# A change to a kernel

A Trainium2 kernel in raw Bass. Each change is traced through the code before it is run; then its result is given, and at the end why.

## The inputs

The reference program's inputs, by name, type and shape:

~~~text
x: float32 [16, 256, 256]
ctx_1024: float32 [16, 256, 256]
g_xattn: float32 [1]
g_ffn: float32 [1]
L0_xattn_W_kv: float32 [512, 256]
L0_xattn_b_kv: float32 [512]
L0_xattn_W_out: float32 [256, 256]
L0_xattn_b_out: float32 [256]
L0_ffn_gate_w: float32 [8, 256]
L0_ffn_w1: float32 [8, 256, 1024]
L0_ffn_w2: float32 [8, 1024, 256]
~~~

## The kernel

This version passes the check below. Parts that the changes do not touch are left out, as marked.

~~~python
from contextlib import ExitStack
import concourse.bass as bass
from concourse import mybir
def flamingo_gated_block_kernel(nc, x, ctx_in, g_xattn, g_ffn, W_kv, b_kv, W_out, b_out, gate_w, w1, w2, out):
    fp32 = mybir.dt.float32
    bf16 = mybir.dt.bfloat16
    f32r = mybir.dt.float32r
    u32 = mybir.dt.uint32
    ALU = mybir.AluOpType
    ACT = mybir.ActivationFunctionType
    AX = mybir.AxisListType
    B, T, D = x.shape
    E, _, F = w1.shape
    P = 128
    H = 16
    DK = D // H
    CAP = 2 * T // E
    G = 4
    BG = B // G
    J = T // P
    TG = BG * J
    DC = D // P
    FC = F // P
    PR = BG // 2
    EARLY, LATE, ROUTING = (10, 11), (12, 12), (4, 12)
    HV, HP = max(LATE), H - min(ROUTING)
    EPS = 1e-5
    Q = 4
    FQ = F // Q
    NT = G * TG
    NE = G * E
    LAG = 3
    XB = 6
    N0 = E + LAG
# ... lines 35 to 37 left out
    routing = lambda s: s % TG == 2 and s > TG
# ... lines 39 to 46 left out
    w1x_d = nc.dram_tensor("w1_parts", [E * Q, P, 2, DC, FQ], fp32).ap()
    xn_d = [nc.dram_tensor(f"xn_scratch{g}", [TG * P, D], fp32).ap() for g in range(G)]
    es = ExitStack()
    with es:
        def sb(name, shape, dt=fp32):
            return es.enter_context(nc.sbuf_tensor(name, shape, dt))
        def sb_overlaid(first, second):
            with nc.sbuf_tensor(*first) as one:
                pass
            return one, sb(*second)
        def sem(name):
            return es.enter_context(nc.semaphore(name))
        def sems(name, k):
            return [sem(f"{name}{i}") for i in range(k)]
# ... lines 61 to 64 left out
        tanh_g = sb("tanh_g", [P, 2])
# ... lines 66 to 85 left out
        S = sb("S", [P, H * DK])
# ... lines 87 to 99 left out
        exp_warm = sb("exp_warm", [P, 1])
# ... lines 101 to 113 left out
        work = sb("work", [R0, T])
        top_p = sb("top_p", [R0, CAP])
        top_i = sb("top_i", [R0, CAP], u32)
        lists2 = sb("lists2", [R0, 2, 2, CAP])
        spare = sb("spare", [P, 1])
        ids = sb("ids", [P, 2, PR * E], u32)
        gts = sb("gts", [P, 2, PR * E])
        xg = sb("xg", [P, 2, PR, D])
        xin = sb("xin", [P, 2, 2, DC, BG * CAP], f32r)
        hl, hT = sb_overlaid(("hl", [P, 2, FC, BG * CAP], f32r), ("hT", [P, 2, FC, BG * CAP], fp32))
        w1in, w1s = sb_overlaid(("w1in", [P, Q, 2, DC, FQ], fp32), ("w1s", [P, Q, 2, DC, FQ], f32r))
        w2l, w2s = sb_overlaid(("w2l", [P, 2, FC, D], f32r), ("w2s", [P, 2, FC, D], fp32))
        w1raw = sb("w1raw", [P, 2, Q, DC, FQ])
        w2h = sb("w2h", [P, FC, D], f32r)
        hp0 = sb("hp0", [P, FC, BG * CAP], f32r)
        hh = [hp0[:, :, :], hp1[:, 0:FC * BG * CAP].rearrange("p (f n) -> p f n", f=FC)]
        ys = sb("ys", [P, 2, PR, D])
        bank = [es.enter_context(nc.psum_tensor(f"bank{i}", [P, 512], fp32)) for i in range(8)]
        KV, S0, S1, HB, YB, XT = bank[0:2], bank[2], bank[3], bank[4:6], bank[6], bank[7]
        LB = HB + [YB, XT]
        rest_loaded = sem("rest_loaded")
        setup_loaded, setup_b, gates_loaded, gates_tanh = sem("setup_loaded"), sem("setup_b"), sem("gates_loaded"), sem("gates_tanh")
        ident_ready, consts_ready, base_ready = sem("ident_ready"), sem("consts_ready"), sem("base_ready")
        setup_t, setup_ev = sem("setup_t"), sem("setup_ev")
        bias_rows, bias_step, bias_moved = sem("bias_rows"), sem("bias_step"), sem("bias_moved")
        grec_ready, eps_ready, ve_set, shift_ready = sem("grec_ready"), sem("eps_ready"), sem("ve_set"), sem("shift_ready")
        shift2_ready, mean2_ready = sem("shift2_ready"), sem("mean2_ready")
        x_loaded, c_loaded = sems("x_loaded", XB), sems("c_loaded", 2)
        ctT_psum, ctT_ready, kv_psum, kvs_ready = sem("ctT_psum"), sem("ctT_ready"), sem("kv_psum"), sem("kvs_ready")
        x_step, vex_ready, st_x2, mv_ready, ve_ready, rs_ready = (
            sem("x_step"), sem("vex_ready"), sem("st_x2"), sem("mv_ready"), sem("ve_ready"), sem("rs_ready"))
        q_ready, xn_ready = sem("q_ready"), sem("xn_ready")
        prodv_s, prodp_s, tree_s = sem("prodv_s"), sem("prodp_s"), sem("tree_s")
        Sv_done, Sp_done, mx_done, Sc_ready, E_ready, den_done, rden_done = (
            sem("Sv_done"), sem("Sp_done"), sem("mx_done"), sem("Sc_ready"), sem("E_ready"), sem("den_done"), sem("rden_done"))
        cov_done, cop_done, con_ready = sem("cov_done"), sem("cop_done"), sem("con_ready")
        coT_psum, coT_ready, wo_psum, x2_ready = sem("coT_psum"), sem("coT_ready"), sem("wo_psum"), sem("x2_ready")
        x2_stored, xn_stored = sems("x2_stored", 2), sems("xn_stored", 2)
        xnT_psum, xnT_ready, lg_psum, lg_ready = sem("xnT_psum"), sem("xnT_ready"), sem("lg_psum"), sem("lg_ready")
        gstep, gexp_ready, pr_ready, prT_psum, work_ready, found8, removed8, lists_ready = (
            sem("gstep"), sem("gexp_ready"), sem("pr_ready"), sem("prT_psum"), sem("work_ready"), sem("found8"),
            sem("removed8"), sem("lists_ready"))
        route_psum, ids_ready, gts_ready = sem("route_psum"), sem("ids_ready"), sem("gts_ready")
        xg_loaded, xt_psum, xh_ready, xin_ready = (
            [sems("xg_even", 2), sems("xg_odd", 2)], sem("xt_psum"), sem("xh_ready"), sem("xin_ready"))
        w2h_ready, w2l_ready, hh_ready, hl_ready = sem("w2h_ready"), sem("w2l_ready"), sem("hh_ready"), sem("hl_ready")
        w1_loaded, w2_loaded = sems("w1_loaded", Q), sems("w2_loaded", 2)
        raw_loaded, high_made, low_psum, low_made, parts_stored = (
            [sems("raw_even", Q), sems("raw_odd", Q)], sem("high_made"), sem("low_psum"), sem("low_made"), sems("parts_stored", Q))
        minus_ready = sem("minus_ready")
        h_psum, h_ready, y_psum, y_ready = sem("h_psum"), sem("h_ready"), sem("y_psum"), sem("y_ready")
        added = sems("added", PR)
        block = es.enter_context(nc.Block())
        @block.sync
        def _(sp):
            def load_x(t):
                if t >= XB:
                    sp.wait_ge(x2_ready, t - XB + 1)
                sp.dma_start(xt[:, t % XB, :], x_t[t]).then_inc(x_loaded[t % XB], 16)
            def load_c(t):
                if t >= 2:
                    sp.wait_ge(ctT_psum, t - 1)
                sp.dma_start(ct[:, t % 2, :], c_t[t]).then_inc(c_loaded[t % 2], 16)
            def store_x2(t):
                sp.wait_ge(x2_ready, t + 1)
                sp.dma_start(o_t[t], x2[:, t % 2, :]).then_inc(x2_stored[t % 2], 16)
            def store_xn(t):
                sp.wait_ge(xn_ready, t + 1)
                sp.dma_start(xn_d[t // TG][P * (t % TG):P * (t % TG) + P, :], xn[:, t % 2, :]).then_inc(xn_stored[t % 2], 16)
            def load_w1(n, k):
                if n > 0:
                    sp.wait_ge(h_psum, Q * (n - 1) + k + 1)
                sp.dma_start(w1in[:, k], w1x_d[Q * (n % E) + k]).then_inc(w1_loaded[k], 16)
            def load_raw(e, k):
                if e > 1:
                    sp.wait_ge(low_psum, Q * (e - 2) + k + 1)
                sp.dma_start(w1raw[:, e % 2, k], w1_q[e, k]).then_inc(raw_loaded[e % 2][k], 16)
            def store_parts(e, k):
                sp.wait_ge(low_made, Q * e + k + 1)
                sp.dma_start(w1x_d[Q * e + k], w1s[:, k].bitcast(fp32)).then_inc(parts_stored[k], 16)
            def load_w2(n):
                if n >= 2:
                    sp.wait_ge(y_psum, 2 * (n - 1))
                sp.dma_start(w2s[:, n % 2, :, :], w2_d[n % E]).then_inc(w2_loaded[n % 2], 16)
# ... lines 198 to 269 left out
        def _(pool):
            def share(heads, in0, in1, dst, n_tree, done):
# ... lines 272 to 283 left out
                pool.tensor_tensor(dst.rearrange("p (r b) -> p r b", b=1), src[:, :, 0:1], src[:, :, 1:2], ALU.add).then_inc(done, 1)
            def rsqrt(n):
                if n < NT:
                    pool.wait_ge(vex_ready, n + 1)
                if n >= 3:
                    pool.wait_ge(ve_ready, n - 2)
                if n >= 1:
                    pool.wait_ge(q_ready, min(n, NT))
                if n >= 4:
                    pool.wait_ge(xn_ready, n - 3)
                pool.tensor_tensor(rs[:, :], ve[:, :], neg_half[:, :], ALU.pow).then_inc(rs_ready, 1)
            def scores(t):
                hk = heads(t)[0]
                qi = q[:, t % 2, :].rearrange("p (h d) -> p h d", d=DK)[:, hk:H, :]
                Kv = kvs[:, t % 2, 0:D].rearrange("p (t d) -> p t d", d=DK)
                pool.wait_ge(q_ready, t + 1)
                pool.wait_ge(kvs_ready, t + 1)
                if t > 0:
                    pool.wait_ge(Sc_ready, t)
                share(H - hk, Kv, qi, S[:, hk * DK:H * DK], 2 * t, Sp_done)
            def values(t):
                hc = heads(t)[1]
                Vv = kvs[:, t % 2, D:2 * D].rearrange("p (d t) -> p d t", t=DK)
                Ev = Ex[:, :].rearrange("p (h t) -> p h t", t=DK)[:, hc:H, :]
                pool.wait_ge(E_ready, t + 1)
                if t > 0:
                    pool.wait_ge(con_ready, t)
                share(H - hc, Vv, Ev, co[:, hc * DK:H * DK], 2 * t + 1, cop_done)
            def gather(n):
                g, e = n // E, n % E
                if e == 0:
                    pool.wait_ge(ids_ready, 2 * (g + 1))
                    for stored in xn_stored:
                        pool.wait_ge(stored, 16 * (TG // 2) * (g + 1))
                if n >= 2:
                    pool.wait_ge(xt_psum, n - 1)
                for p in range(PR):
                    pool.indirect_dma_start(out=xg[:, n % 2, p, :], out_offset=None, in_=xn_d[g][:, :],
                                            in_offset=bass.IndirectOffsetOnAxis(ap=ids[:, g % 2, p * E + e:p * E + e + 1], axis=0)
                                            ).then_inc(xg_loaded[n % 2][p], 16)
            def add_rows(n):
                g, e = n // E, n % E
                if e == 0:
                    for stored in x2_stored:
                        pool.wait_ge(stored, 16 * (TG // 2) * (g + 1))
                for p in range(PR):
                    pool.wait_ge(y_ready, 2 * n + p + 1)
                    if n > 0:
                        pool.wait_ge(added[p], 16 * n)
                    pool.indirect_dma_start(out=out_rows[:, :],
                                            out_offset=bass.IndirectOffsetOnAxis(ap=ids[:, g % 2, p * E + e:p * E + e + 1], axis=0),
                                            in_=ys[:, n % 2, p, :], in_offset=None, element_offset=g * TG * P * D,
                                            compute_op=ALU.add).then_inc(added[p], 16)
            def rows_in(s):
                m = s - E - 1
                if m >= 0 and m % E != 0 and m < NE:
                    gather(m)
            def first_rows_in(s):
                m = s - E - 2
                if m >= 0 and m % E == 0 and m < NE:
                    gather(m)
            def rows_out(s):
                if 0 <= s - N0 - 2 < NE:
                    add_rows(s - N0 - 2)
            pool.memset(neg_half[:, :], -0.5).then_inc(consts_ready, 1)
            pool.memset(ident[:, :], 0.0).then_inc(ident_ready, 1)
            pool.wait_ge(ident_ready, 1)
            pool.affine_select(out=ident[:, :], in_=ident[:, :], compare_op=ALU.not_equal, fill=1.0,
                               base=0, pattern=[[-1, P]], channel_multiplier=1).then_inc(ident_ready, 1)
            pool.wait_ge(ident_ready, 2)
            pool.tensor_scalar(minus_ident[:, :], ident[:, :], -1.0, None, ALU.mult).then_inc(minus_ready, 1)
            for beta in range(2):
                for p in range(PR):
                    ins = pool.memset(row_base[:, beta, p:p + 1], float(T * (2 * p + beta)))
            ins.then_inc(base_ready, 1)
            pool.memset(eps[:, :], EPS).then_inc(eps_ready, 1)
            pool.memset(ve[:, :], 1.0).then_inc(ve_set, 1)
            pool.wait_ge(consts_ready, 1)
            pool.wait_ge(ve_set, 1)
            rsqrt(0)
            pool.wait_ge(bias_moved, 3 * 16)
            for s in range(NT):
                scores(s)
                rsqrt(s + 1)
                rows_out(s)
                first_rows_in(s)
                if not routing(s):
                    rows_in(s)
                values(s)
                if routing(s):
                    rows_in(s)
            rsqrt(NT + 1)
            gather(n1 + 1)
            rsqrt(NT + 2)
            add_rows(n1 - 3)
            add_rows(n1 - 2)
            gather(n1 + 2)
            gather(n1 + 3)
            add_rows(n1 - 1)
            add_rows(n1)
            for n in range(n1 + 4, NE):
                gather(n)
# ... lines 386 to 389 left out
        def _(dve):
            def wait_apart(sem, value):
                dve.wait_ge(sem, value)
                dve.memset(spare[:, :], 0.0)
            def products(heads, in0, in1, dst, n, done):
                full = [P, heads, DK, DK]
                in0, in1 = in0.unsqueeze(1).broadcast_to(full), in1.unsqueeze(2).broadcast_to(full)
                pv = prod_v[:, 0:heads * DK * DK].rearrange("p (h a b) -> p h a b", a=DK, b=DK)
                dve.tensor_tensor(pv, in0, in1, ALU.mult).then_inc(prodv_s, 1)
                dve.wait_ge(prodv_s, n + 1)
                dve.tensor_reduce(dst, prod_v[:, 0:heads * DK * DK].rearrange("p (r b) -> p r b", b=DK), axis=AX.X, op=ALU.add).then_inc(done, 1)
            def stats(t):
                dve.wait_ge(x2_ready, t + 1)
                dve.bn_stats(st2[:, :], x2[:, t % 2, :]).then_inc(st_x2, 1)
                wait_apart(st_x2, t + 1)
                dve.bn_aggr(mv2[:, :], st2[:, :]).then_inc(mv_ready, 1)
                dve.wait_ge(mv_ready, t + 1)
                dve.wait_ge(rs_ready, t + 3)
                dve.tensor_scalar(ve[:, 1:2], mv2[:, 1:2], EPS, None, ALU.add).then_inc(ve_ready, 1)
                dve.tensor_scalar(x2_mean[:, t % 2:t % 2 + 1], mv2[:, 0:1], -1.0, None, ALU.mult).then_inc(mean2_ready, 1)
            def residual(t):
                dve.wait_ge(wo_psum, t + 1)
                if t >= 2:
                    dve.wait_ge(x2_stored[t % 2], 16 * (t // 2))
                dve.scalar_tensor_tensor(x2[:, t % 2, :], S0[:, 0:D], tanh_g[:, 0:1], xt[:, t % XB, :],
                                         ALU.mult, ALU.add).then_inc(x2_ready, 1)
            def tile(t):
# ... lines 417 to 419 left out
                Kp = kvp[:, 0:D].rearrange("p (t d) -> p t d", d=DK)
                Vp = kvp[:, D:2 * D].rearrange("p (d t) -> p d t", t=DK)
                qi = q[:, t % 2, :].rearrange("p (h d) -> p h d", d=DK)[:, 0:hk, :]
                Ev = Ex[:, :].rearrange("p (h t) -> p h t", t=DK)
                dve.wait_ge(kvs_ready, t + 1)
                dve.wait_ge(q_ready, t + 1)
                products(hk, Kp, qi, S[:, 0:hk * DK], 2 * t, Sv_done)
                if routing(t):
                    choose_tokens(t // TG - 1)
                dve.wait_ge(Sp_done, t + 1)
                dve.wait_ge(Sv_done, t + 1)
                Sv = S[:, :].rearrange("p (h t) -> p h t", t=DK)
                dve.reduce_max(row_max, Sv, AX.X).then_inc(mx_done, 1)
                dve.wait_ge(mx_done, t + 1)
                if t > 0:
                    dve.wait_ge(E_ready, t)
                dve.tensor_tensor(Sc[:, :].rearrange("p (h t) -> p h t", t=DK), Sv,
                                  row_max.unsqueeze(2).broadcast_to([P, H, DK]), ALU.subtract).then_inc(Sc_ready, 1)
                if t > 0 and not routing(t):
                    residual(t - 1)
                if routing(t):
                    routes(t // TG - 1)
                dve.wait_ge(E_ready, t + 1)
                dve.tensor_reduce(den[:, :], Ev, axis=AX.X, op=ALU.add).then_inc(den_done, 1)
                products(hc, Vp, Ev[:, 0:hc, :], co[:, 0:hc * DK], 2 * t + 1, cov_done)
                if t > 0 and routing(t):
                    residual(t - 1)
                if t > 0:
                    stats(t - 1)
                if 0 <= t - N0 + 1:
                    low_tokens(t - N0 + 1)
                if routing(t + 1):
                    gate_start(t // TG - 1)
                dve.wait_ge(den_done, t + 1)
                dve.reciprocal(row_rec, den[:, :]).then_inc(rden_done, 1)
                dve.wait_ge(rden_done, t + 1)
                dve.wait_ge(cop_done, t + 1)
                dve.wait_ge(cov_done, t + 1)
                if t > 0:
                    dve.wait_ge(coT_psum, t)
                dve.tensor_tensor(con[:, :].rearrange("p (h d) -> p h d", d=DK), co[:, :].rearrange("p (h d) -> p h d", d=DK),
                                  row_rec.unsqueeze(2).broadcast_to([P, H, DK]), ALU.mult).then_inc(con_ready, 1)
            v8 = lambda m: m[:, :, :, :].rearrange("p j b e -> p (j b) e")
            gmx, grec = KV[1][:, 2 * H:2 * H + J * BG], KV[1][:, 3 * H:3 * H + J * BG]
            bc = lambda m: m.unsqueeze(2).broadcast_to([P, J * BG, E])
            def gate_start(g):
                dve.wait_ge(lg_ready, TG * (g + 1))
                dve.reduce_max(gmx, v8(lg), AX.X).then_inc(gstep, 1)
                dve.wait_ge(gstep, 3 * g + 1)
                dve.tensor_tensor(v8(lgs), v8(lg), bc(gmx), ALU.subtract).then_inc(gstep, 1)
            def gate_probs(g):
                dve.wait_ge(gexp_ready, g + 1)
                dve.reduce_sum(gsum[:, :], v8(pe_), AX.X).then_inc(gstep, 1)
                dve.wait_ge(gstep, 3 * g + 3)
                dve.reciprocal(grec, gsum[:, :]).then_inc(grec_ready, 1)
                dve.wait_ge(grec_ready, g + 1)
                dve.tensor_tensor(v8(pr), v8(pe_), bc(grec), ALU.mult).then_inc(pr_ready, 1)
            def take_probs(g):
                dve.wait_ge(prT_psum, g + 1)
                dve.tensor_copy(work[:, :], XT[0:R0, 0:T]).then_inc(work_ready, 1)
                wait_apart(work_ready, g + 1)
                if g > 0:
                    dve.wait_ge(route_psum, g)
            def top_rounds(g, rounds):
                for r in rounds:
                    n = g * (CAP // 8) + r
                    eight = slice(8 * r, 8 * r + 8)
                    dve.max(top_p[:, eight], work[:, :]).then_inc(found8, 1)
                    wait_apart(found8, n + 1)
                    dve.max_index(top_i[:, eight], top_p[:, eight], work[:, :])
                    dve.match_replace(work[:, :], top_p[:, eight], work[:, :], -1.0).then_inc(removed8, 1)
                    wait_apart(removed8, n + 1)
            def lists_out(g):
                for v, src in enumerate((top_i, top_p)):
                    dve.tensor_copy(lists2[:, v], src[:, :].unsqueeze(1).broadcast_to([R0, 2, CAP])).then_inc(lists_ready, 1)
            def choose_tokens(g):
                take_probs(g)
                top_rounds(g, range(CAP // 8))
                lists_out(g)
            def routes(g):
                dve.wait_ge(route_psum, g + 1)
                if g >= 2:
                    for done in added:
                        dve.wait_ge(done, 16 * E * (g - 1))
                lists = XT[:, T:T + 2 * R0].rearrange("q (v p b e) -> q v p b e", v=2, b=2, e=E)
                for beta in range(2):
                    rows = slice(CAP * beta, CAP * (beta + 1))
                    dve.tensor_tensor(ids[rows, g % 2, :].rearrange("q (p e) -> q p e", e=E), lists[rows, 0, :, beta, :],
                                      row_base[rows, beta, :].unsqueeze(2).broadcast_to([CAP, PR, E]), ALU.add).then_inc(ids_ready, 1)
                for beta in range(2):
                    rows = slice(CAP * beta, CAP * (beta + 1))
                    dve.tensor_scalar(gts[rows, g % 2, :].rearrange("q (p e) -> q p e", e=E), lists[rows, 1, :, beta, :],
                                      tanh_g[rows, 1:2], None, ALU.mult).then_inc(gts_ready, 1)
            def low_tokens(n):
                dve.wait_ge(xh_ready, n + 1)
                dve.tensor_tensor(xin[:, n % 2, 1].rearrange("p c n -> p (c n)"), XT[:, :],
                                  xin[:, n % 2, 0].rearrange("p c n -> p (c n)").bitcast(fp32), ALU.subtract).then_inc(xin_ready, 1)
# ... lines 517 to 573 left out
        def _(act):
            def copy(dst, src, done):
                act.activation(dst, src, ACT.Copy).then_inc(done, 1)
            def take_ctT(t):
                act.wait_ge(ctT_psum, t + 1)
                copy(ctT[:, :, :].rearrange("p c t -> p (c t)"), S0[:, 0:D], ctT_ready)
            def take_kv(t):
                act.wait_ge(kv_psum, t + 1)
                if t >= 2:
                    act.wait_ge(cop_done, t - 1)
                copy(kvs[:, t % 2, :], KV[t % 2][:, :], kvs_ready)
            def exponentials(t):
                act.wait_ge(Sc_ready, t + 1)
                if t > 0:
                    act.wait_ge(cov_done, t)
                    act.wait_ge(cop_done, t)
                act.activation(Ex[:, :], Sc[:, :], ACT.Exp, scale=DK ** -0.5).then_inc(E_ready, 1)
            def take_coT(t):
                act.wait_ge(coT_psum, t + 1)
                copy(coT[:, :, :].rearrange("p c t -> p (c t)"), S1[:, 0:D], coT_ready)
            def x_stats(t):
                act.wait_ge(x_loaded[t % XB], 16 * (t // XB) + 16)
                act.activation(x_junk[:, :], xt[:, t % XB, :], ACT.Copy, accum_out=x_sum[:, :]).then_inc(x_step, 1)
                act.wait_ge(x_step, 3 * t + 1)
                act.activation(x_mean[:, t % 2:t % 2 + 1], x_sum[:, :], ACT.Copy, scale=-1.0 / D).then_inc(x_step, 1)
                act.wait_ge(x_step, 3 * t + 2)
                act.activation(x_junk[:, :], xt[:, t % XB, :], ACT.Square, bias=x_mean[:, t % 2:t % 2 + 1],
                               accum_out=x_square[:, :]).then_inc(x_step, 1)
                act.wait_ge(x_step, 3 * t + 3)
                if t > 0:
                    act.wait_ge(rs_ready, t)
                act.activation(ve[:, 0:1], x_square[:, :], ACT.Identity, bias=eps[:, :], scale=1.0 / D).then_inc(vex_ready, 1)
            def make_q(t):
                act.wait_ge(rs_ready, t + 1)
                act.activation(x_shift[:, :], x_mean[:, t % 2:t % 2 + 1], ACT.Copy, scale=rs[:, 0:1]).then_inc(shift_ready, 1)
                act.wait_ge(shift_ready, t + 1)
                if t >= 2:
                    act.wait_ge(Sv_done, t - 1)
                    act.wait_ge(Sp_done, t - 1)
                act.activation(q[:, t % 2, :], xt[:, t % XB, :], ACT.Identity, bias=x_shift[:, :], scale=rs[:, 0:1]).then_inc(q_ready, 1)
            def make_xn(t):
                act.wait_ge(rs_ready, t + 4)
                act.wait_ge(mean2_ready, t + 1)
                act.activation(x2_shift[:, :], x2_mean[:, t % 2:t % 2 + 1], ACT.Copy, scale=rs[:, 1:2]).then_inc(shift2_ready, 1)
                act.wait_ge(shift2_ready, t + 1)
                if t >= 2:
                    act.wait_ge(xnT_psum, t - 1)
                    act.wait_ge(xn_stored[t % 2], 16 * (t // 2))
                act.activation(xn[:, t % 2, :], x2[:, t % 2, :], ACT.Identity, bias=x2_shift[:, :], scale=rs[:, 1:2]).then_inc(xn_ready, 1)
            def take_xnT(t):
                act.wait_ge(xnT_psum, t + 1)
                copy(xnT[:, :, :].rearrange("p c t -> p (c t)"), S1[:, 0:D], xnT_ready)
            def take_logits(t):
                act.wait_ge(lg_psum, t + 1)
                i = t % TG
                copy(lg[:, i % J, i // J, :], S1[:, D:D + E], lg_ready)
            def gate_exp(g):
                act.wait_ge(gstep, 3 * g + 2)
                act.activation(pe_[:, :, :, :].rearrange("p j b e -> p (j b e)"),
                               lgs[:, :, :, :].rearrange("p j b e -> p (j b e)"), ACT.Exp).then_inc(gexp_ready, 1)
            def take_xh(n):
                act.wait_ge(xt_psum, n + 1)
                copy(xin[:, n % 2, 0].rearrange("p c n -> p (c n)"), XT[:, :], xh_ready)
            def gelu(n, k):
                act.wait_ge(h_psum, Q * n + k + 1)
                act.activation(hT[:, n % 2, 2 * k:2 * k + 2, :].rearrange("p f n -> p (f n)"), HB[k % 2][:, :], ACT.Gelu).then_inc(h_ready, 1)
            def take_y(n):
                g, e = n // E, n % E
                act.wait_ge(y_psum, 2 * n + 2)
                if e == 0:
                    act.wait_ge(gts_ready, 2 * (g + 1))
                for p in range(PR):
                    if n >= 2:
                        act.wait_ge(added[p], 16 * (n - 1))
                    act.activation(ys[:, n % 2, p, :], YB[:, D * p:D * (p + 1)], ACT.Copy,
                                   scale=gts[:, g % 2, p * E + e:p * E + e + 1]).then_inc(y_ready, 1)
            def make_high(e, k):
                act.wait_ge(raw_loaded[e % 2][k], 16 * (e // 2 + 1))
                if e > 0:
                    act.wait_ge(parts_stored[k], 16 * e)
                copy(w1s[:, k, 0], w1raw[:, e % 2, k], high_made)
            def take_low(e, k):
                act.wait_ge(low_psum, Q * e + k + 1)
                copy(w1s[:, k, 1], LB[k][:, :].rearrange("p (c f) -> p c f", c=DC), low_made)
# ... lines 658 to 673 left out
            act.wait_ge(gates_loaded, 2 * 16)
            act.activation(tanh_g[:, :], gates[:, :], ACT.Tanh).then_inc(gates_tanh, 1)
            act.wait_ge(eps_ready, 1)
            act.wait_ge(ve_set, 1)
            x_stats(0)
            take_kv(0)
            make_q(0)
            take_ctT(1)
            x_stats(1)
            for s in range(N0 - 1):
                if s > 0:
                    take_coT(s - 1)
                take_kv(s + 1)
                if s < E:
                    make_high(s, 0)
                    make_high(s, 1)
                exponentials(s)
                if s < E:
                    take_low(s, 0)
                    take_low(s, 1)
                make_q(s + 1)
                if s >= 2:
                    make_xn(s - 2)
                if s < E:
                    make_high(s, 2)
                    make_high(s, 3)
                x_stats(s + 2)
                if s >= 2:
                    take_xnT(s - 2)
                if s < E:
                    take_low(s, 2)
                    take_low(s, 3)
                if s >= 2:
                    take_logits(s - 2)
                take_ctT(s + 2)
                if routing(s + 1):
                    gate_exp(s // TG - 1)
            for s in range(N0 - 1, NT):
                n = s - N0
                if n >= 0 and s + 1 < NT:
                    take_ctT(s + 1)
                if 0 <= n < NE:
                    gelu(n, 0)
                    gelu(n, 1)
                if 0 < s <= NT:
                    take_coT(s - 1)
                if n >= 0 and s < NT and not routing(s):
                    act.activation(exp_warm[:, :], tanh_g[:, 0:1], ACT.Exp)
                if s + 1 < NT:
                    take_kv(s + 1)
                if s < NT and not routing(s):
                    exponentials(s)
                if 0 <= n + 1 < NE and not routing(s):
                    take_xh(n + 1)
                if s <= NT + 1:
                    make_xn(s - 2)
                if n >= 0:
                    if s + 2 < NT:
                        x_stats(s + 2)
                    if s <= NT + 1:
                        take_xnT(s - 2)
                if 0 <= n < NE:
                    gelu(n, 2)
                    gelu(n, 3)
                if routing(s) and 0 <= n - 1 < NE:
                    take_y(n - 1)
                if s >= 2 and n < 0:
                    take_xnT(s - 2)
                if s <= NT + 1:
                    take_logits(s - 2)
                if s + 2 < NT and n < 0:
                    x_stats(s + 2)
                if s + 1 < NT:
                    make_q(s + 1)
                if routing(s + 1) and s <= NT + 1:
                    gate_exp(s // TG - 1)
                if s < NT and routing(s):
                    exponentials(s)
                if 0 <= n + 1 < NE and routing(s):
                    take_xh(n + 1)
                if 0 <= n - 1 < NE and not routing(s):
                    take_y(n - 1)
            n = n1 - 1
            gelu(n, 0)
            gelu(n, 1)
            take_coT(NT - 1)
            make_xn(NT - 2)
            take_xh(n + 1)
            take_xnT(NT - 2)
            make_xn(NT - 1)
            take_logits(NT - 2)
            take_xnT(NT - 1)
            gelu(n, 2)
            take_logits(NT - 1)
            gate_exp(gl)
            gelu(n, 3)
            take_y(n - 1)
            gelu(n + 1, 0)
            gelu(n + 1, 1)
            take_xh(n + 2)
            gelu(n + 1, 2)
            take_y(n)
            gelu(n + 1, 3)
            gelu(n + 2, 0)
            gelu(n + 2, 1)
            take_y(n + 1)
            take_xh(n + 3)
            gelu(n + 2, 2)
            gelu(n + 2, 3)
            for n in range(NE - E, NE):
                gelu(n, 0)
                gelu(n, 1)
                if n + 1 < NE:
                    take_xh(n + 1)
                gelu(n, 2)
                gelu(n, 3)
                take_y(n - 1)
            take_y(NE - 1)
        @block.tensor
        def _(pe):
            def transposes(dst, src, n):
                for c in range(n):
                    ins = pe.transpose(dst[:, P * c:P * (c + 1)], src[:, P * c:P * (c + 1)], ident[:, :])
                return ins
            def ctx_transposes(t):
                pe.wait_ge(c_loaded[t % 2], 16 * (t // 2) + 16)
                if 2 <= t <= N0:
                    pe.wait_ge(ctT_ready, t)
                    pe.wait_ge(x2_ready, t - 2)
                elif t > N0:
                    pe.wait_ge(x2_ready, t - 2)
                transposes(S0, ct[:, t % 2, :], DC).then_inc(ctT_psum, 1)
            def project_kv(t):
                pe.wait_ge(ctT_ready, t + 1)
                if t >= 2:
                    pe.wait_ge(cov_done, t - 1)
                for c in range(DC):
                    pe.matmul(KV[t % 2][:, :], ctT[:, c, :], wkvT[:, c, :], start=(c == 0), stop=False)
                if t == 0:
                    pe.wait_ge(bias_step, 5)
                    for k in range(3):
                        ins = pe.matmul(KV[0][:, :], ones_b[0:1, :], bias_pc[0:1, k, 0:2 * D], start=False, stop=(k == 2))
                    ins.then_inc(kv_psum, 1)
                    return
                if t == 1:
                    pe.wait_ge(bias_moved, 3 * 16)
                pe.matmul(KV[t % 2][:, :], ones_b[:, :], bias_b[:, 0:2 * D], start=False, stop=True).then_inc(kv_psum, 1)
            def co_transposes(t):
                pe.wait_ge(con_ready, t + 1)
                if t >= 2:
                    pe.wait_ge(lg_ready, t - 1)
                transposes(S1, con[:, :], DC).then_inc(coT_psum, 1)
            def project_out(t):
                pe.wait_ge(coT_ready, t + 1)
                for c in range(DC):
                    pe.matmul(S0[:, 0:D], coT[:, c, :], woT[:, c, :], start=(c == 0), stop=False)
                pe.matmul(S0[:, 0:D], ones_b[:, :], bias_b[:, 2 * D:3 * D], start=False, stop=True).then_inc(wo_psum, 1)
            def xn_transposes(t):
                pe.wait_ge(xn_ready, t + 1)
                if t == NT - 1:
                    pe.wait_ge(lg_ready, t)
                transposes(S1, xn[:, t % 2, :], DC).then_inc(xnT_psum, 1)
            def logits(t):
                pe.wait_ge(xnT_ready, t + 1)
                for c in range(DC):
                    ins = pe.matmul(S1[:, D:D + E], xnT[:, c, :], gwT[:, c, :], start=(c == 0), stop=(c == DC - 1))
                ins.then_inc(lg_psum, 1)
            def prob_transposes(g):
                pe.wait_ge(pr_ready, g + 1)
                pe.wait_ge(xin_ready, E * g if g < gl else n1 + 1)
                for j in range(J):
                    ins = pe.transpose(XT[0:R0, P * j:P * (j + 1)], pr[:, j, :, :].rearrange("p b e -> p (b e)"), ident[:, :])
                ins.then_inc(prT_psum, 1)
            def route_columns(g):
                pe.wait_ge(lists_ready, 2 * (g + 1))
                pe.wait_ge(xin_ready, E * g)
                for v in range(2):
                    ins = pe.matmul(XT[:, T + R0 * v:T + R0 * (v + 1)], lists2[:, v].rearrange("r b s -> r (b s)"),
                                    ident[0:R0, 0:R0], start=True, stop=True)
                ins.then_inc(route_psum, 1)
            def token_transposes(n):
                if n >= 1:
                    pe.wait_ge(xin_ready, n)
                if n % E == 0:
                    pe.wait_ge(gts_ready, 2 * (n // E + 1))
                if n == NE - E - 1:
                    pe.wait_ge(work_ready, G)
                for p in range(PR):
                    pe.wait_ge(xg_loaded[n % 2][p], 16 * (n // 2 + 1))
                    for c in range(DC):
                        ins = pe.transpose(XT[:, D * c + P * p:D * c + P * (p + 1)], xg[:, n % 2, p, P * c:P * (c + 1)], ident[:, :])
                ins.then_inc(xt_psum, 1)
            def hidden(n, k):
                pe.wait_ge(w1_loaded[k], 16 * (n + 1))
                if k == 0:
                    pe.wait_ge(xin_ready, n + 1)
                if 4 * n + k >= 2:
                    pe.wait_ge(h_ready, 4 * n + k - 1)
                terms = [(c, w, x_) for c in range(DC) for w, x_ in ((0, 0), (0, 1), (1, 0))]
                for f in range(2):
                    for m, (c, w, x_) in enumerate(terms):
                        ins = pe.matmul(HB[k % 2][:, D * f:D * (f + 1)], w1in[:, k, w, c, P * f:P * (f + 1)].bitcast(f32r),
                                        xin[:, n % 2, x_, c, :], start=(m == 0), stop=(m == len(terms) - 1))
                ins.then_inc(h_psum, 1)
            def outputs(n, p):
                last = n >= NE - E
                m = n - (NE - E)
                if p == 0:
                    if last:
                        pe.wait_ge(hl_ready, Q * (m + 1))
                    else:
                        pe.wait_ge(w2_loaded[n % 2], 16 * (n // 2) + 16)
                        pe.wait_ge(h_ready, 4 * n + 4)
                    if n > 0:
                        pe.wait_ge(y_ready, 2 * n)
                cols = slice(P * p, P * (p + 1))
                dst = YB[:, D * p:D * (p + 1)]
                for f in range(FC):
                    if not last:
                        ins = pe.matmul(dst, hT[:, n % 2, f, cols], w2s[:, n % 2, f, :], start=(f == 0), stop=(f == FC - 1))
                        continue
                    if p == 0 and f % (FC // 2) == 0:
                        pe.wait_ge(w2l_ready, 2 * m + f // (FC // 2) + 1)
                    pe.matmul(dst, hh[n % 2][:, f, cols], w2h[:, f, :], start=(f == 0), stop=False)
                    pe.matmul(dst, hh[n % 2][:, f, cols], w2l[:, n % 2, f, :], start=False, stop=False)
                    ins = pe.matmul(dst, hl[:, n % 2, f, cols], w2h[:, f, :], start=False, stop=(f == FC - 1))
                ins.then_inc(y_psum, 1)
            def low_part(e, k):
                pe.wait_ge(high_made, Q * e + k + 1)
                if e > 0:
                    pe.wait_ge(low_made, Q * (e - 1) + k + 1)
                pe.matmul(LB[k][:, :], ident[:, :], w1raw[:, e % 2, k].rearrange("p c f -> p (c f)"), start=True, stop=False)
                pe.matmul(LB[k][:, :], minus_ident[:, :], w1s[:, k, 0].rearrange("p c f -> p (c f)"),
                          start=False, stop=True).then_inc(low_psum, 1)
            pe.wait_ge(ident_ready, 2)
            ctx_transposes(0)
            pe.wait_ge(setup_loaded, 4 * 16)
            for c in range(DC):
                for a in range(4):
                    ins = pe.transpose(bank[4 + 2 * c][:, P * a:P * (a + 1)], wrow[:, a, P * c:P * (c + 1)], ident[:, :])
                ins.then_inc(setup_t, 1)
            pe.wait_ge(rest_loaded, 3 * 16)
            for c in range(DC):
                cols = slice(P * c, P * (c + 1))
                for a in range(2):
                    pe.transpose(bank[5 + 2 * c][:, P * a:P * (a + 1)], wrow[:, 4 + a, cols], ident[:, :])
                pe.transpose(bank[5 + 2 * c][:, D:D + E], gwrow[:, cols], ident[0:E, 0:E]).then_inc(setup_t, 1)
            pe.wait_ge(setup_ev, DC)
            ctx_transposes(1)
            project_kv(0)
            pe.wait_ge(setup_ev, 2 * DC)
            pe.wait_ge(minus_ready, 1)
            for s in range(NT):
                n = s - N0
                if n >= 0 and s + 1 < NT:
                    ctx_transposes(s + 1)
                if 0 <= n < NE:
                    hidden(n, 0)
                    hidden(n, 1)
                if 0 < s <= NT:
                    co_transposes(s - 1)
                if routing(s) and s <= NT + 2:
                    if s // TG == 1:
                        pe.wait_ge(low_made, Q * E)
                    prob_transposes(s // TG - 1)
                if s + 1 < NT:
                    project_kv(s + 1)
                if 0 < s <= NT:
                    project_out(s - 1)
                if not (routing(s) and s <= NT + 2) and 0 <= n + 1 < NE:
                    token_transposes(n + 1)
                if 0 <= n - 1 < NE:
                    outputs(n - 1, 0)
                if n >= 0 and s <= NT + 1:
                    xn_transposes(s - 2)
                if 0 <= n < NE:
                    hidden(n, 2)
                    hidden(n, 3)
                if s < E:
                    for k in range(2):
                        low_part(s, k)
                if 2 <= s < N0 - 1:
                    xn_transposes(s - 2)
                if s < E:
                    for k in range(2, Q):
                        low_part(s, k)
                if 2 <= s < N0 - 1:
                    logits(s - 2)
                if s < N0 - 1:
                    ctx_transposes(s + 2)
                if n >= 0 and s <= NT + 1:
                    logits(s - 2)
                if routing(s) and s <= NT + 2:
                    if 0 <= n - 1 < NE:
                        outputs(n - 1, 1)
                    route_columns(s // TG - 1)
                if s == N0 - 1:
                    xn_transposes(s - 2)
                    logits(s - 2)
                if routing(s) and s <= NT + 2:
                    token_transposes(n + 1)
                elif 0 <= n - 1 < NE:
                    outputs(n - 1, 1)
            n = n1 - 1
            hidden(n, 0)
            hidden(n, 1)
            co_transposes(NT - 1)
            token_transposes(n + 1)
            project_out(NT - 1)
            xn_transposes(NT - 2)
            hidden(n, 2)
            logits(NT - 2)
            outputs(n - 1, 0)
            xn_transposes(NT - 1)
            logits(NT - 1)
            outputs(n - 1, 1)
            hidden(n, 3)
            prob_transposes(gl)
            hidden(n + 1, 0)
            hidden(n + 1, 1)
            token_transposes(n + 2)
            outputs(n, 0)
            outputs(n, 1)
            hidden(n + 1, 2)
            hidden(n + 1, 3)
            route_columns(gl)
            hidden(n + 2, 0)
            hidden(n + 2, 1)
            outputs(n + 1, 0)
            outputs(n + 1, 1)
            token_transposes(n + 3)
            hidden(n + 2, 2)
            hidden(n + 2, 3)
            for n in range(NE - E, NE):
                hidden(n, 0)
                hidden(n, 1)
                if n + 1 < NE:
                    token_transposes(n + 1)
                outputs(n - 1, 0)
                hidden(n, 2)
                hidden(n, 3)
                outputs(n - 1, 1)
            outputs(NE - 1, 0)
            outputs(NE - 1, 1)
_INS = ['x', 'ctx_1024', 'g_xattn', 'g_ffn', 'L0_xattn_W_kv', 'L0_xattn_b_kv', 'L0_xattn_W_out', 'L0_xattn_b_out',
        'L0_ffn_gate_w', 'L0_ffn_w1', 'L0_ffn_w2']
_OUTS = [((16, 256, 256), 'float32')]
def kernel(**inputs):
# ... lines 1022 to 1027 left out
    for name in _INS:
        a = _np.ascontiguousarray(inputs[name])
        arrays[f"in_{name}_dram"] = a
        args.append(nc.dram_tensor(f"in_{name}_dram", a.shape, _mybir.dt.from_np(a.dtype), kind="ExternalInput").ap())
    for i, (shape, dtype) in enumerate(_OUTS):
        dt = _mybir.dt.from_np(_np.dtype(dtype))
        args.append(nc.dram_tensor(f"out_{i}_dram", shape, dt, kind="ExternalOutput").ap())
# ... lines 1035 to 1039 left out
~~~

## The check

Each version is built for the chip and then run in the instruction-level simulator with its race detector on. The run must end, and the outputs must be finite and agree with the reference within bounds. A version can fail by a data race, a semaphore race, a deadlock, NaN or inf, wrong values, a read of memory that it has not written, or a refusal by the build. The simulator fills memory that was never written with NaN and refuses most reads of bytes that still belong to an earlier tile.

## Change 1, to the kernel above

~~~diff
--- before.py
+++ after.py
@@ -363,8 +363,11 @@
             rsqrt(0)
             pool.wait_ge(bias_moved, 3 * 16)
             for s in range(NT):
+                if routing(s):
+                    rsqrt(s + 1)
                 scores(s)
-                rsqrt(s + 1)
+                if not routing(s):
+                    rsqrt(s + 1)
                 rows_out(s)
                 first_rows_in(s)
                 if not routing(s):
@@ -435,15 +438,13 @@
                     dve.wait_ge(E_ready, t)
                 dve.tensor_tensor(Sc[:, :].rearrange("p (h t) -> p h t", t=DK), Sv,
                                   row_max.unsqueeze(2).broadcast_to([P, H, DK]), ALU.subtract).then_inc(Sc_ready, 1)
-                if t > 0 and not routing(t):
+                if t > 0:
                     residual(t - 1)
                 if routing(t):
                     routes(t // TG - 1)
                 dve.wait_ge(E_ready, t + 1)
                 dve.tensor_reduce(den[:, :], Ev, axis=AX.X, op=ALU.add).then_inc(den_done, 1)
                 products(hc, Vp, Ev[:, 0:hc, :], co[:, 0:hc * DK], 2 * t + 1, cov_done)
-                if t > 0 and routing(t):
-                    residual(t - 1)
                 if t > 0:
                     stats(t - 1)
                 if 0 <= t - N0 + 1:
@@ -487,8 +488,9 @@
                     dve.max(top_p[:, eight], work[:, :]).then_inc(found8, 1)
                     wait_apart(found8, n + 1)
                     dve.max_index(top_i[:, eight], top_p[:, eight], work[:, :])
-                    dve.match_replace(work[:, :], top_p[:, eight], work[:, :], -1.0).then_inc(removed8, 1)
-                    wait_apart(removed8, n + 1)
+                    if r < CAP // 8 - 1:
+                        dve.match_replace(work[:, :], top_p[:, eight], work[:, :], -1.0).then_inc(removed8, 1)
+                        wait_apart(removed8, g * (CAP // 8 - 1) + r + 1)
             def lists_out(g):
                 for v, src in enumerate((top_i, top_p)):
                     dve.tensor_copy(lists2[:, v], src[:, :].unsqueeze(1).broadcast_to([R0, 2, CAP])).then_inc(lists_ready, 1)
@@ -710,48 +712,49 @@
                     gate_exp(s // TG - 1)
             for s in range(N0 - 1, NT):
                 n = s - N0
-                if n >= 0 and s + 1 < NT:
+                if routing(s):
+                    if n >= 0:
+                        take_ctT(s + 1)
+                        gelu(n, 0)
+                        gelu(n, 1)
+                    take_coT(s - 1)
+                    take_kv(s + 1)
+                    make_xn(s - 2)
+                    x_stats(s + 2)
+                    take_xnT(s - 2)
+                    if n >= 0:
+                        gelu(n, 2)
+                        gelu(n, 3)
+                    take_logits(s - 2)
+                    make_q(s + 1)
+                    act.activation(exp_warm[:, :], tanh_g[:, 0:1], ACT.Exp)
+                    exponentials(s)
+                    if n >= 1:
+                        take_y(n - 1)
+                    take_xh(n + 1)
+                    continue
+                if s + 1 < NT:
                     take_ctT(s + 1)
-                if 0 <= n < NE:
-                    gelu(n, 0)
-                    gelu(n, 1)
-                if 0 < s <= NT:
-                    take_coT(s - 1)
-                if n >= 0 and s < NT and not routing(s):
-                    act.activation(exp_warm[:, :], tanh_g[:, 0:1], ACT.Exp)
+                gelu(n, 0)
+                gelu(n, 1)
+                take_coT(s - 1)
+                act.activation(exp_warm[:, :], tanh_g[:, 0:1], ACT.Exp)
                 if s + 1 < NT:
                     take_kv(s + 1)
-                if s < NT and not routing(s):
-                    exponentials(s)
-                if 0 <= n + 1 < NE and not routing(s):
-                    take_xh(n + 1)
-                if s <= NT + 1:
-                    make_xn(s - 2)
-                if n >= 0:
-                    if s + 2 < NT:
-                        x_stats(s + 2)
-                    if s <= NT + 1:
-                        take_xnT(s - 2)
-                if 0 <= n < NE:
-                    gelu(n, 2)
-                    gelu(n, 3)
-                if routing(s) and 0 <= n - 1 < NE:
-                    take_y(n - 1)
-                if s >= 2 and n < 0:
-                    take_xnT(s - 2)
-                if s <= NT + 1:
-                    take_logits(s - 2)
-                if s + 2 < NT and n < 0:
+                exponentials(s)
+                take_xh(n + 1)
+                make_xn(s - 2)
+                if s + 2 < NT:
                     x_stats(s + 2)
+                take_xnT(s - 2)
+                gelu(n, 2)
+                gelu(n, 3)
+                take_logits(s - 2)
                 if s + 1 < NT:
                     make_q(s + 1)
-                if routing(s + 1) and s <= NT + 1:
+                if routing(s + 1):
                     gate_exp(s // TG - 1)
-                if s < NT and routing(s):
-                    exponentials(s)
-                if 0 <= n + 1 < NE and routing(s):
-                    take_xh(n + 1)
-                if 0 <= n - 1 < NE and not routing(s):
+                if n >= 1:
                     take_y(n - 1)
             n = n1 - 1
             gelu(n, 0)
@@ -923,57 +926,52 @@
             project_kv(0)
             pe.wait_ge(setup_ev, 2 * DC)
             pe.wait_ge(minus_ready, 1)
-            for s in range(NT):
-                n = s - N0
-                if n >= 0 and s + 1 < NT:
-                    ctx_transposes(s + 1)
-                if 0 <= n < NE:
-                    hidden(n, 0)
-                    hidden(n, 1)
-                if 0 < s <= NT:
+            for s in range(N0 - 1):
+                if s > 0:
                     co_transposes(s - 1)
-                if routing(s) and s <= NT + 2:
-                    if s // TG == 1:
-                        pe.wait_ge(low_made, Q * E)
-                    prob_transposes(s // TG - 1)
-                if s + 1 < NT:
-                    project_kv(s + 1)
-                if 0 < s <= NT:
+                project_kv(s + 1)
+                if s > 0:
                     project_out(s - 1)
-                if not (routing(s) and s <= NT + 2) and 0 <= n + 1 < NE:
-                    token_transposes(n + 1)
-                if 0 <= n - 1 < NE:
-                    outputs(n - 1, 0)
-                if n >= 0 and s <= NT + 1:
-                    xn_transposes(s - 2)
-                if 0 <= n < NE:
-                    hidden(n, 2)
-                    hidden(n, 3)
                 if s < E:
                     for k in range(2):
                         low_part(s, k)
-                if 2 <= s < N0 - 1:
+                if s >= 2:
                     xn_transposes(s - 2)
                 if s < E:
                     for k in range(2, Q):
                         low_part(s, k)
-                if 2 <= s < N0 - 1:
+                if s >= 2:
                     logits(s - 2)
-                if s < N0 - 1:
-                    ctx_transposes(s + 2)
-                if n >= 0 and s <= NT + 1:
-                    logits(s - 2)
-                if routing(s) and s <= NT + 2:
-                    if 0 <= n - 1 < NE:
-                        outputs(n - 1, 1)
+                ctx_transposes(s + 2)
+            pe.wait_ge(low_made, Q * E)
+            for s in range(N0 - 1, NT):
+                n = s - N0
+                if n >= 0 and s + 1 < NT:
+                    ctx_transposes(s + 1)
+                if routing(s):
+                    prob_transposes(s // TG - 1)
+                if n >= 0:
+                    hidden(n, 0)
+                    hidden(n, 1)
+                co_transposes(s - 1)
+                if s + 1 < NT:
+                    project_kv(s + 1)
+                project_out(s - 1)
+                if not routing(s):
+                    token_transposes(n + 1)
+                if n >= 1:
+                    outputs(n - 1, 0)
+                xn_transposes(s - 2)
+                if n >= 0:
+                    hidden(n, 2)
+                    hidden(n, 3)
+                logits(s - 2)
+                if routing(s):
                     route_columns(s // TG - 1)
-                if s == N0 - 1:
-                    xn_transposes(s - 2)
-                    logits(s - 2)
-                if routing(s) and s <= NT + 2:
+                if n >= 1:
+                    outputs(n - 1, 1)
+                if routing(s):
                     token_transposes(n + 1)
-                elif 0 <= n - 1 < NE:
-                    outputs(n - 1, 1)
             n = n1 - 1
             hidden(n, 0)
             hidden(n, 1)
~~~

### Trace

1. Hunks in diff order.
 - Pool main loop: in routing steps `rsqrt(s + 1)` moves before `scores(s)` (rs, ve, rs_ready).
 - DVE `tile`: `residual(t - 1)` in a routing tile moves before `routes` (x2, S0, x2_ready).
 - DVE `top_rounds`: the last round drops `match_replace` and its `wait_apart`; the removed8 target becomes `g * (CAP // 8 - 1) + r + 1` (work, top_p, top_i, removed8).
 - ACT loop from `N0 - 1`: a separate routing branch with `x_stats` earlier, `exp_warm` added, and `take_y` before `take_xh`.
 - PE loop: split at `N0 - 1`; `prob_transposes` goes before `hidden`, `route_columns` before `outputs(n - 1, 1)`, and the low_made wait is hoisted.

2. Constants. B=16, T=D=256, G=4, BG=4, J=2, TG=8, NT=32. `NE`, `N0` and the waits fit E=8, so CAP=64, CAP//8=8, N0=11. Routing steps are s=10, 18, 26, with n=-1, 7, 15.

3. Pool hunk. Can `rsqrt(19)` before `scores(18)` stall for ever? It waits vex_ready 20 (`x_stats(19)`, ACT s=17), ve_ready 17 (`stats(16)`, tile 17), q_ready 19 (`make_q(18)`, ACT s=17) and xn_ready 16 (`make_xn(15)`, ACT s=17). None needs `scores(18)`. At s=10, `rsqrt(11)` needs 12, 9, 11 and 8, all met by step 9. At s=26, `rsqrt(27)` needs 28, 25, 27 and 24, met by step 25. Both columns of rs have been read by then, because q_ready and xn_ready follow those reads.

4. `residual(17)` in tile 18 waits wo_psum 18. PE at s=18 runs `ctx_transposes(19)`, `prob_transposes(1)`, `hidden(7,0)`, `hidden(7,1)`, `co_transposes(17)`, `project_kv(19)`, `project_out(17)`. Does any of these need DVE past residual? `prob_transposes(1)` needs pr_ready 2, which must come before `choose_tokens`, since that one waits prT_psum. `hidden(7,0)` needs h_ready 27 and `hidden(7,1)` needs 28, both from ACT s=17. `project_kv(19)` needs ctT_ready 20 and cov_done 18. `project_out(17)` needs `take_coT(17)`. No cycle.
 The x2 slot 1 reader `make_xn(15)` is finished: Sp_done 19 comes from `scores(18)`, now behind `rsqrt(19)`, which waited xn_ready 16. The next S0 writer, `ctx_transposes(20)`, waits x2_ready 18.

5. PE and bank XT. `prob_transposes(1)` waits xin_ready 8, which follows both `take_xh(7)` and `low_tokens(7)` reading XT. The first trip, s=10, has the hoisted `pe.wait_ge(low_made, Q * E)`, 32, reached by ACT at s=7. `route_columns(1)` waits lists_ready 4, later than the DVE copy out of XT. `token_transposes(8)` waits gts_ready 4, after `routes` has read XT. KV[1], holding gmx and grec, is next written by `project_kv(11)` or `project_kv(19)`, still behind the pr_ready wait. S1: `project_out` waits coT_ready before `xn_transposes` overwrites S1, and `co_transposes` waits lg_ready. These banks are covered.

6. ACT routing branch, s=18. `make_xn(16)` needs rs_ready 20 and mean2_ready 17; `x_stats(20)` needs rs_ready 20; `exponentials(18)` needs Sc_ready 19, which DVE signals before residual. `take_y(6)` needs y_psum 14 from `outputs(6,1)`, which follows `route_columns(1)`; that needs only lists, produced before `routes` blocks. `take_xh(8)` then needs xt_psum 9. DVE's `low_tokens(8)` waits for it, and nothing in that chain waits for `low_tokens(8)`. At s=10, n=-1, the guards skip gelu and take_y. At s=31 the loop ends with `take_y(19)`, and the tail begins at `gelu(21, 0)` and takes y(20). The order stays acyclic.

7. removed8 counts. Seven increments per group: g=0 waits 1..7, g=1 waits 8..14, g=3 ends at 28. found8 keeps eight per group and its target `n + 1` is unchanged. No printed line outside `top_rounds` waits on removed8, so the numbers agree.

8. What went away with the last `match_replace`? In `top_rounds` the index write is `dve.max_index(top_i[:, eight], top_p[:, eight], work[:, :])`, with no `then_inc`. Earlier, round 7 continued with `match_replace(...).then_inc(removed8, 1)` and `wait_apart(removed8, n + 1)`: a later instruction of the same in-order engine had completed, and a wait plus a memset stood before the next reader.

9. Trace of g=0, r=7 after the change. `max` writes top_p[:, 56:64] and increments found8 to 8; `wait_apart(found8, 8)` passes; `max_index` writes top_i[:, 56:64]; the guard `r < CAP // 8 - 1` is 7 < 7, false. The function returns. `choose_tokens` calls `lists_out(g)` next, whose first trip, v=0, is `dve.tensor_copy(lists2[:, v], src[:, :]...)` with src = top_i, reading all 64 columns, columns 56:64 included.

10. Does anything order that read after that write? Between them there is no wait and no other DVE instruction. found8 was incremented by `max`, ahead of `max_index`, so the passed wait says nothing about `max_index`. The remaining removed8 wait belongs to round 6. The next semaphore, lists_ready, is signalled by the reading copy itself. Could the queue's own order serve? The Trainium skill's page on the Vector engine says that the pipeline flush between ops does not make a same-engine read-after-write safe: with no semaphore, the tail of a tile just written is seen stale. Here the 8 columns read are exactly such a tail. The kernel elsewhere waits for the same kind of pair, as in `dve.wait_ge(prodv_s, n + 1)` between product and reduce.

11. Is top_p hit too? Its last write is `max`, covered by `wait_apart(found8, n + 1)`, so only top_i is exposed. Earlier rounds keep match_replace and its wait, so only columns 56:64 are. Every group going through `choose_tokens`, first at tile 10, makes the pair. The driver for the last group lies in left-out lines and is not needed.

12. Weighing. The Pool, residual, ACT and PE moves close on their waits, with no cycle and no unguarded bank. The unordered write and read of top_i[:, 56:64] is present on every schedule, first at tile 10, and a race detector meets it before any output is compared. Stale indices could give wrong values, but only afterwards. The forecast is a data race on top_i.

Verdict before the run: it fails with a data race (chance of passing: 6 in 100).

### Result

The version failed with a data race.

~~~text
RaceCondition: Single-core race (core 0)
READ(top_i) without proper synchronization with prior op WRITE(top_i) which is DVE instruction #201, but this READ is only synchronized with DVE instructions through #199.
Prior Instruction I-2659 : DVE MaxIndex out=[dt.uint32@top_i_set+56:[[64, 32], [1, 8]]] in=[dt.float32@top_p_set+56:[[64, 32], [1, 8]], dt.float32@work_set:[[256, 32], [1, 256]]] 
Current Instruction I-2660 : DVE TensorCopy out=[dt.float32@lists2_set:[[256, 32], [1, 128]]] in=[dt.uint32@top_i_set:[[64, 32], [0, 2], [1, 64]]]  update:S[lists_ready]++1
~~~

## Trying a fix

Step 10 found it. The write I-2659, DVE #201, is the last round's `max_index` into `top_i` from column 56; the read I-2660 is the `lists2` copy, ordered only through #199. The repair here is to count that `max_index` on a semaphore and wait before `lists_out`.

~~~diff
--- before.py
+++ after.py
@@ -488,8 +488,9 @@
                     dve.max(top_p[:, eight], work[:, :]).then_inc(found8, 1)
                     wait_apart(found8, n + 1)
-                    dve.max_index(top_i[:, eight], top_p[:, eight], work[:, :])
+                    ins = dve.max_index(top_i[:, eight], top_p[:, eight], work[:, :])
                     if r < CAP // 8 - 1:
-                        dve.match_replace(work[:, :], top_p[:, eight], work[:, :], -1.0).then_inc(removed8, 1)
-                        wait_apart(removed8, g * (CAP // 8 - 1) + r + 1)
+                        ins = dve.match_replace(work[:, :], top_p[:, eight], work[:, :], -1.0)
+                    ins.then_inc(removed8, 1)
+                    wait_apart(removed8, n + 1)
             def lists_out(g):
                 for v, src in enumerate((top_i, top_p)):
~~~

The last `max_index` now increments `removed8`, and `wait_apart(removed8, n + 1)` holds back both the copy of `top_i` and the next group's write of `work`. Each group again adds eight counts, so `n + 1` fits every round, and the last `match_replace` stays dropped. The remaining risk is a second fault in the Pool, ACT or PE reordering, which the early stop at the first group's lists could have hidden; the waits recounted there hold. Chance of passing: 88 in 100.

The patched version passed the check.

The pass confirms that an increment on the last `max_index`, waited for before `lists_out`, removes the race, and that no second fault showed; the patched version was not run on a chip. It is a cure: the new increment and wait stand at the unordered pair. The last `match_replace` stays dropped, but the last round's `wait_apart`, with its memset, is back, and so is the count of eight per group on `removed8`. Whether that memset is needed was not tested. No other printed place needs mending. The reordered Pool, DVE, ACT and PE hunks passed together, and none was tested alone.

## Why change 1 failed

The deciding rule is on the Trainium skill's page on the Vector engine: a read after a write on that engine, with no semaphore and no intervening op, is not safe, and a tail just written was measured stale on trn2. The copy could therefore read stale indices there; this exact pair was not run on a chip. Before the change, the increment on `match_replace`, behind `max_index` on the same queue, and the wait for it protected the copy.

The trace in hindsight. The forecast was right, by the right cause. Step 10 decided it, with step 8 naming the lost increment and step 9 the last-round arithmetic. Step 1 is loose on the ACT branch: `x_stats` comes earlier only at s=10, and `take_y` already stood before `take_xh` in routing steps; what moved is `take_y`, to after `exponentials`. Step 6's "the tail begins at `gelu(21, 0)`" rests on `n1`, whose definition is left out; 21 fits the loop's end but is inferred. Step 6 is also wrong that `route_columns(1)` needs only lists: it waits `xin_ready` 8 too, which `prob_transposes(1)` has already waited for, so no cycle follows. Step 7's "g=3 ends at 28" likewise relies on the last group's driver, which is left out. The patched version keeps the reordered Pool, ACT and PE loops, so its pass supports steps 3 to 6 in the simulator only.

To carry over. When a change drops an instruction and its wait, even only on a loop's last trip, check which earlier un-signalled write on that Vector queue was covered only by that increment, and who reads it next.
